# A change to a kernel

A Trainium2 kernel in raw Bass. Each change is traced through the code before it is run; then its result is given, and at the end why.

## The inputs

From the reference program:

~~~python
kernel_name = 'mk_macaron_d2_jaxref_r8_16af80'
~~~

The reference program's inputs, by name, type and shape:

~~~text
L0_attn_x: float32 [4, 1024, 128]
L0_attn_Wqkv: float32 [384, 128]
L0_attn_Wout: float32 [128, 128]
L0_attn_bout: float32 [128]
L0_ffn_router_w: float32 [8, 128]
L0_ffn_expert_bias: float32 [8]
L0_ffn_w1: float32 [8, 256, 128]
L0_ffn_w3: float32 [8, 256, 128]
L0_ffn_w2: float32 [8, 128, 256]
L0_ffn_sw1: float32 [2, 256, 128]
L0_ffn_sw3: float32 [2, 256, 128]
L0_ffn_sw2: float32 [2, 128, 256]
L1_attn_in_proj_weight: float32 [3072, 128]
L1_attn_in_proj_bias: float32 [3072]
L1_attn_out_proj_weight: float32 [128, 1024]
L1_attn_out_proj_bias: float32 [128]
L1_ffn_w_gate: float32 [352, 128]
L1_ffn_w_up: float32 [352, 128]
L1_ffn_w_down: float32 [128, 352]
~~~

## The kernel

This version passes the check below. Parts that the changes do not touch are left out, as marked.

~~~python
import concourse.bass as bass
from concourse import mybir
from contextlib import ExitStack
F32 = mybir.dt.float32
F32R = mybir.dt.float32r
ALU = mybir.AluOpType
ACT = mybir.ActivationFunctionType
AX = mybir.AxisListType
P = 128
D = 128
NT = 32
QT = 4
W = QT * P
NW = NT // QT
# ... lines 15 to 42 left out
    def sb(self, name, shape, dt=F32):
        return self.stack.enter_context(self.nc.sbuf_tensor(f"{self.name}_{name}", shape, dt))
    def ps(self, name, shape, dt=F32):
        return self.stack.enter_context(self.nc.psum_tensor(f"{self.name}_{name}", shape, dt))
    def sem(self, name):
        self.sems.append(self.stack.enter_context(self.nc.semaphore(f"{self.name}_{name}")))
        return self.sems[-1]
def need(engine, sem, n):
    if not isinstance(n, int) or n > 0:
        engine.wait_ge(sem, n)
# ... lines 53 to 67 left out
        last = nc.vector.bn_aggr(mv[:, 2 * k:2 * k + 2], stats[:, 6 * k:6 * k + 6])
# ... lines 69 to 93 left out
    def __init__(self, engine, sem, base=0):
        self.engine, self.sem, self.base, self.n = engine, sem, base, 0
# ... lines 96 to 100 left out
    def done(self, i):
        self.count(i)
        self.last_done()
E_ROUTED, E_SHARED, HID = 8, 2, 256
E_ALL = E_ROUTED + E_SHARED
GU = 2 * HID
HC = HID // P
BIG = 3.0e38
TOKENS = NT * P
SLOT_TILES = 2 * NT + E_ROUTED
FULL_TILES = NT - E_ROUTED + 1
LAST_FIRST_TILE = NT + E_ROUTED - 1
SLOTS = SLOT_TILES * P
ROW = D + 2
QUADS = -(-SLOT_TILES // QT)
PAIRS = SLOT_TILES // 2
RING = 6
ROUND = 2.0 ** 23
class MoeWeights:
    def __init__(self, nc, C, s):
# ... lines 121 to 127 stand in the diff
def moe_stage(nc, C, name, Wt, turn, fp4=None):
    X, ident, xh, xl, rank = C["X"], C["ident"], C["xh"], C["xl"], C["rank"]
    wh, wl, w2, d = Wt.wh, Wt.wl, Wt.w2, C["dram"]
    y_dram, xs_dram = C["y_dram"], C["xs_dram"][turn]
    sent1, sent2, y_sent = C["sent1"], C["sent2"], C["y_sent"]
# ... lines 133 to 135 left out
    tiles_of = lambda q: min(QT, SLOT_TILES - q * QT)
    held = lambda u: sum(tiles_of(q) for q in range(u, QUADS, RING))
    landed = lambda u, n: 16 * (turn * held(u) + min(QT * n, held(u)))
    NCHUNK = E_SHARED * HC
    ND = NW * NCHUNK
    COUNT2, GATES_AT = 6, 6
    with Scope(nc, name) as s:
        XN = s.sb("XN", [P, NT, ROW])
        before, slot_ids = s.sb("before", [P, P]), s.sb("slot_ids", [1, SLOT_TILES])
        ids, restart = s.sb("ids", [P, 2, NT]), s.sb("restart", [P, E_ROUTED * NT])
        raw = s.sb("raw", [P, E_ALL * GU])
        mv = s.sb("mv", [P, NT * 2])
        std, rstd, tmp = s.sb("std", [P, NT]), s.sb("rstd", [P, NT]), s.sb("tmp", [P, 2 * NT])
        L, eq, L2 = s.sb("L", [P, NT, 8]), s.sb("eq", [P, NT, 8]), s.sb("L2", [P, NT, 8])
# ... lines 150 to 153 left out
        cum = [s.sb(f"cum{u}", [P, 8]) for u in range(2)]
        left, left_tiles, from_first, to_last = (s.sb(n, [P, 8]) for n in ("left", "left_tiles", "from_first", "to_last"))
        bounds, owner = s.sb("bounds", [1, 3 * E_ROUTED]), s.sb("owner", [1, SLOT_TILES])
        OWNERS_AT, OWN = (12, 13, 14, 16), SLOT_TILES // 4
        own = s.sb("own", [1, SLOT_TILES], mybir.dt.int32)
# ... lines 159 to 168 stand in the diff
        yq = [s.sb(f"yq{u}", [P, QT, D]) for u in range(RING)]
# ... lines 170 to 175 stand in the diff
        sgu_loaded = s.sem("sgu_loaded")
        gu_loaded, w2_loaded, router_loaded, tables_loaded, padded = (
            s.sem(x) for x in ("gu_loaded", "w2_loaded", "router_loaded", "tables_loaded", "padded"))
        w_high, w_low = s.sem("w_high"), s.sem("w_low")
        var_ready, std_ready, step = s.sem("var_ready"), s.sem("std_ready"), s.sem("step")
        xn_ready, xt_in_psum, high_ready, low_ready, routed, copied = (
            s.sem(x) for x in ("xn_ready", "xt_in_psum", "high_ready", "low_ready", "routed", "copied"))
# ... lines 183 to 185 left out
        gate_ready, up_ready, silu_ready, h_ready, h_used, yT_ready, y_turned, x_updated = (
            s.sem(x) for x in ("gate_ready", "up_ready", "silu_ready", "h_ready", "h_used", "yT_ready", "y_turned", "x_updated"))
        xq_loaded = [s.sem(f"xq_loaded{u}") for u in range(RING)]
        q_turned, q_high, q_low, gu_ready, q_silu, q_h, h_turned, hT_kept, yq_ready, yq_kept = (
            s.sem(x) for x in ("q_turned", "q_high", "q_low", "gu_ready", "q_silu", "q_h", "h_turned", "hT_kept", "yq_ready", "yq_kept"))
# ... lines 191 to 195 left out
        YB = [XN[:, :, :].rearrange("p t c -> p (t c)")[:, 0:NT * D], raw[:, 0:NT * D]]
        wide = lambda t: t[:, :].unsqueeze(2).to_broadcast([P, NT, 8])
        results = [po, tp[1]]
        TURN_AT = (25, 27)
        turned = lambda q: (pm, tp[1], tp[0])[min(q, 2)]
# ... lines 201 to 206 left out
            f_loaded, f_step, f_turned = s.sem("f_loaded"), s.sem("f_step"), s.sem("f_turned")
            F_FIRST, F_STEPS = 10, 8
        g_of, up_of = (lambda i: gu[0][:, i, :]), (lambda i: gu[1][:, i, :])
        with nc.Block() as block:
# ... lines 211 to 217 stand in the diff
                for dst, src in ((before[:, :], "c_before"), (slot_ids[:, :], "c_slot_ids"),
                                 (ids[:, :, :].rearrange("p k t -> p (k t)"), "c_ids"), (restart[:, :], "c_restart")):
                    sp.dma_start(dst, d[src]).then_inc(tables_loaded, 16)
                sp.dma_start(w2[:, E_ROUTED * HC * D:], d["sw2"]).then_inc(w2_loaded, 16)
                sp.dma_start(w2[:, 0:E_ROUTED * HC * D], d["w2"]).then_inc(w2_loaded, 16)
                sp.dma_start(xs_dram, d["c_pad"]).then_inc(padded, 16)
                def load_back(k, parts=range(PARTS)):
                    for part in parts:
                        c = slice(part * NT * D // PARTS, (part + 1) * NT * D // PARTS)
# ... lines 227 to 237 left out
                for q in range(QUADS):
# ... lines 239 to 246 left out
                    rows_of = xs_dram[q * W:q * W + tiles_of(q) * P, :]
                    sp.dma_start(xq[q % RING][:, 0:tiles_of(q), :], rows_of.rearrange("(j p) c -> p j c", p=P)).then_inc(xq_loaded[q % RING], 16)
# ... lines 249 to 253 left out
            @block.gpsimd
            def _(pool):
                g_ = nc.gpsimd
                I32 = mybir.dt.int32
# ... lines 258 to 263 stand in the diff
                pool.wait_ge(tables_loaded, 64)
                g_.tensor_copy(XN[:, :, D:D + 1].bitcast(I32), ids[:, 0, :].unsqueeze(2)).then_inc(tagged, 1)
                g_.memset(XN[:, :, D + 1:D + 2], 1.0).then_inc(tagged, 1)
                pool.wait_ge(tagged, 2)
# ... lines 268 to 274 left out
                for half in range(2):
                    t = slice(half * NT // 2, (half + 1) * NT // 2)
                    pool.wait_ge(sent1[half], HALF1)
                    g_.tensor_copy(XN[:, t, D:D + 1].bitcast(I32), ids[:, 1, t].unsqueeze(2)).then_inc(tagged, 1)
                    g_.tensor_copy(XN[:, t, D + 1:D + 2], g2[:, t].unsqueeze(2)).then_inc(tagged, 1)
                    pool.wait_ge(tagged, 4 + 2 * half)
                    send(1, half, sent2)
                for j in range(SLOT_TILES):
                    q = j // QT
                    pool.wait_ge(yq_kept, j + 1)
                    pool.wait_ge(xq_loaded[q % RING], 16 * (q // RING + 1))
                    g_.indirect_dma_start(y_dram, bass.IndirectOffsetOnAxis(xq[q % RING][:, j % QT, D:D + 1].bitcast(I32), 0),
                                          yq[q % RING][:, j % QT, :], None).then_inc(y_sent[q % RING], 16)
# ... lines 288 to 319 stand in the diff
                        pe.wait_ge(dest_ready, 2)
                    if q == 2:
                        pe.wait_ge(x_updated, NW)
                    if q > 2:
                        pe.wait_ge(q_low, q)
                    for j in range(tiles_of(q)):
                        last = nc.tensor.transpose(turned(q)[:, j * P:(j + 1) * P], xq[q % RING][:, j, 0:D], ident[:, :])
                    last.then_inc(q_turned, 1)
                def gate_up(r, es):
                    q = r // 2
                    pe.wait_ge(q_low, q + 1)
                    if r == 0:
                        pe.wait_ge(silu_ready, ND)
                        pe.wait_ge(w_low, 1 + PIECES)
                    if r == 1:
                        pe.wait_ge(h_ready, ND)
# ... lines 336 to 341 left out
                def turn_hidden(r):
                    pe.wait_ge(q_h, r + 1)
                    need(pe, hT_kept, r)
                    for u in range(2):
                        for c in range(HC):
                            o = (u * HC + c) * P
                            last = nc.tensor.transpose(pm[:, o:o + P], h[r % 2][:, o:o + P], ident[:, :])
                    last.then_inc(h_turned, 1)
                def down(r, es):
                    pe.wait_ge(hT_kept, r + 1)
                    if r == 0:
                        pe.wait_ge(yT_ready, NW)
                    need(pe, yq_kept, 2 * (r - 1))
                    for u in range(2):
                        o = u * P
                        for c in range(HC):
                            last = mm(results[r % 2][:, o:o + P], hT[r % 2][:, u, c, :], w2[:, bass.ds(es[u] * (HC * D) + c * D, D)], start=(c == 0), stop=(c == HC - 1), skip_group_check=True)
# ... lines 359 to 380 stand in the diff
                shared_gate_up(0)
                shared_gate_up(1)
                for n in range(ND):
                    if n == ND - 1:
                        gate_up(0, es[0])
                    shared_down(n)
                    if n + 2 < ND:
                        shared_gate_up(n + 2)
                    if n in (0, COUNT2):
# ... lines 390 to 394 left out
                        mm(pm[:, 0:NT * 8], ones[:, :], cv, start=True, stop=True, skip_group_check=True)
                        mm(pm[:, NT * 8:2 * NT * 8], before[:, :], cv, start=True, stop=True, skip_group_check=True).then_inc(summed, 1)
# ... lines 397 to 413 left out
                if fp4:
                    pe.wait_ge(f_step, 1 + F_STEPS)
                    pe.wait_ge(hT_kept, PAIRS)
                    pe.wait_ge(q_low, QUADS)
                    pe.wait_ge(q_h, PAIRS)
                    for bank, i in ((tp[0], 0), (pm, 1)):
                        for c, (a, k) in enumerate(IC):
                            o = (3 * i + c) * P
                            nc.tensor.transpose(bank[:, a:a + k], fw[0:k, o:o + P], ident[0:k, 0:k])
                    for c, (a, k) in enumerate(IC):
                        a = min(a, INNER - P)
                        last = nc.tensor.transpose(gu[0][:, 0, c * D:(c + 1) * D], fw[:, 6 * P + a:6 * P + a + P], ident[:, :])
                    last.then_inc(f_turned, 1)
            @block.scalar
            def _(act):
                a = nc.scalar
                a.activation(warm_table[:, :], ident[:, 0:1], ACT.Sqrt)
# ... lines 431 to 441 stand in the diff
                        a.activation(wh[:, c], raw[:, c], ACT.Copy).then_inc(w_high, 1)
                def high(q):
                    act.wait_ge(q_turned, q + 1)
                    need(act, gu_ready, 2 * (q - 2) + 2)
                    a.activation(xqh[q % 2][:, 0:tiles_of(q) * P], turned(q)[:, 0:tiles_of(q) * P], ACT.Copy).then_inc(q_high, 1)
                def silu(r):
                    act.wait_ge(gu_ready, r + 1)
                    if r < 2:
                        act.wait_ge(h_ready, ND - 1 + r)
                    need(act, q_h, r - 1)
                    a.activation(sg[r % 2][:, :].rearrange("p (u c) -> p u c", u=2), gu[r % 2][:, :, 0:HID], ACT.Silu).then_inc(q_silu, 1)
# ... lines 453 to 460 left out
                act.wait_ge(routed, NW)
                for n in range(ND):
# ... lines 463 to 465 left out
                    act.wait_ge(gate_ready, n + 1)
                    need(act, h_ready, n - 1)
                    a.activation(sg[n % 2][:, :], g_of(n % 2), ACT.Silu).then_inc(silu_ready, 1)
                    if n in HIGH_AT:
                        act.wait_ge(gu_loaded, 16)
                        c = piece(HIGH_AT.index(n))
                        a.activation(wh[:, c], raw[:, c], ACT.Copy).then_inc(w_high, 1)
                    if n % NCHUNK == 0 and n:
                        w = n // NCHUNK - 1
                        act.wait_ge(h_used, NCHUNK * (w + 1))
                        need(act, y_turned, w)
                        a.activation(yT[:, :], po[:, :], ACT.Copy).then_inc(yT_ready, 1)
# ... lines 478 to 480 left out
                act.wait_ge(h_used, ND)
                act.wait_ge(y_turned, NW - 1)
                a.activation(yT[:, :], po[:, :], ACT.Copy).then_inc(yT_ready, 1)
# ... lines 484 to 492 left out
            def _(dve):
# ... lines 494 to 498 left out
                def normalise(w):
                    for j in range(QT):
                        t = w * QT + j
                        v.tensor_scalar(XN[:, t, 0:D], X[:, t * D:(t + 1) * D], mv[:, 2 * t:2 * t + 1], rstd[:, t:t + 1],
# ... lines 503 to 509 stand in the diff
                    need(dve, h_used, n - 1)
                    v.tensor_tensor(h[n % 2][:, :], sg[n % 2][:, :], up_of(n % 2), ALU.mult).then_inc(h_ready, 1)
                def add_back(w):
                    dve.wait_ge(y_turned, w + 1)
                    xw = X[:, w * W:(w + 1) * W]
                    v.scalar_tensor_tensor(xw, tp[0][:, :], 0.5, xw, ALU.mult, ALU.add).then_inc(x_updated, 1)
# ... lines 516 to 529 stand in the diff
                    st.done(v.tensor_tensor(eq[:, :, :], src[:, :, :], wide(m), ALU.is_equal))
                    st.done(v.tensor_tensor(eq[:, :, :], eq[:, :, :], rankv, ALU.mult))
                    st.done(v.tensor_reduce(r1[:, :], eq[:, :, :], AX.X, ALU.max))
                    v.tensor_tensor(one[:, :, :], eq[:, :, :], wide(r1), ALU.is_equal).then_inc(counted, 1)
                    dve.wait_ge(counted, k + 1)
                def order(k, hidden_at):
                    dve.wait_ge(summed, k + 1)
                    st.done(v.tensor_copy(tot[:, :, :], pm[:, 0:NT * 8].rearrange("p (t e) -> p e t", e=8)))
                    st.done(v.tensor_tensor_scan(incl[:, :], restart[:, :], tot[:, :, :].rearrange("p e t -> p (e t)"), 0.0, ALU.mult, ALU.add))
                    iv = incl[:, :].rearrange("p (e t) -> p e t", e=8)
                    st.count(v.tensor_tensor(pos[:, :, :], iv, tot[:, :, :], ALU.subtract))
# ... lines 541 to 566 left out
                def make_room():
                    iv = incl[:, :].rearrange("p (e t) -> p e t", e=8)
                    st.done(v.tensor_tensor(left[:, :], iv[:, :, NT - 1], tiles[:, :], ALU.subtract))
# ... lines 570 to 572 left out
                def make_bounds():
                    e = lambda i: bounds[0:1, i * E_ROUTED:(i + 1) * E_ROUTED]
                    st.count(v.tensor_copy(e(0), cum[0][0:1, :]))
                    st.count(v.tensor_scalar(e(1), from_first[0:1, :], cum[0][0:1, 7:8], float(P), ALU.add, ALU.add))
                    st.done(v.tensor_scalar(e(2), cum[1][0:1, :], cum[0][0:1, 7:8], float(P * E_ROUTED), ALU.add, ALU.add))
                def owners(part):
                    c = slice(part * OWN, (part + 1) * OWN)
                    below = yq[part][0:1, :, :].rearrange("p j c -> p (j c)")[:, 0:OWN * 3 * E_ROUTED].rearrange("p (j e) -> p j e", e=3 * E_ROUTED)
                    st.done(v.tensor_tensor(below, bounds[:, :].unsqueeze(1).to_broadcast([1, OWN, 3 * E_ROUTED]),
                                            slot_ids[:, c].unsqueeze(2).to_broadcast([1, OWN, 3 * E_ROUTED]), ALU.is_le))
                    st.done(v.tensor_reduce(owner[:, c], below, AX.X, ALU.add))
# ... lines 584 to 603 stand in the diff
                st.done(v.tensor_tensor(L2[:, :, :], L2[:, :, :], L[:, :, :], ALU.add))
                shared_hidden(1)
                order(0, 2)
                shared_hidden(3)
                position(one1, p1, 0)
# ... lines 609 to 612 left out
                v.tensor_tensor(dif[:, :], m2[:, :], m1[:, :], ALU.subtract).then_inc(gap_ready, 1)
# ... lines 614 to 639 left out
                def keep_hidden(r):
                    dve.wait_ge(h_turned, r + 1)
                    need(dve, yq_ready, r - 1)
                    v.tensor_copy(hT[r % 2][:, :, :, :].rearrange("p u c k -> p (u c k)"), pm[:, :]).then_inc(hT_kept, 1)
                def quantise_weights(n):
# ... lines 645 to 659 left out
                    if n == 6:
                        v.scalar_tensor_tensor(fy, fm, MAGIC, fy, ALU.max, ALU.subtract).then_inc(f_step, 1)
# ... lines 662 to 677 left out
                if fp4:
# ... lines 679 to 681 left out
                    v.tensor_copy(fp4.wdT[:, :], gu[0][:, 0, 0:3 * D]).then_inc(f_step, 1)
# ... lines 683 to 711 left out
HALF = INNER // 2
# ... lines 713 to 721 left out
def tail_stage(nc, C, name, Wt, out):
    X, ident, mask16, stats, d = C["X"], C["ident"], C["mask16"], C["stats"], C["dram"]
    wguT, wdT = Wt.wguT, Wt.wdT
    AHEAD = 12
# ... lines 726 to 747 left out
    with Scope(nc, name) as s:
# ... lines 749 to 754 left out
        sg = [s.sb(f"sg{u}", [P, HALF]) for u in range(2)]
        xT, hT = s.sb("xT", [P, TP2 * P]), s.sb("hT", [P, TP2 * 3 * P])
        wh, wl, raw = s.sb("wh", [P, 3 * INNER1], F32R), s.sb("wl", [P, 3 * INNER1], F32R), s.sb("raw", [P, 3 * INNER1])
        wo, bqk, bo = s.sb("wo", [P, CH1 * D]), s.sb("bqk", [P, 2 * CH1]), s.sb("bo", [P, D])
        bv, bvw = s.sb("bv", [P, CH1]), s.sb("bvw", [P, CH1, P])
        xn, xh, xl = s.sb("xn", [P, W]), s.sb("xh", [P, NT * P], F32R), s.sb("xl", [P, NT * P], F32R)
# ... lines 761 to 764 left out
        pm = [s.sb(f"pm{u}", [P, 8, SEQ1, PER]) for u in range(2)]
# ... lines 766 to 773 left out
        x_turned, xT_kept, gated, silu_ready, h_ready, h_turned, hT_kept, down_ready, x_updated = (
            s.sem(x) for x in ("x_turned", "xT_kept", "gated", "silu_ready", "h_ready", "h_turned", "hT_kept", "down_ready", "x_updated"))
# ... lines 776 to 785 left out
        with nc.Block() as block:
            @block.sync
            def _(sp):
# ... lines 789 to 794 left out
                sp.dma_start(bo[:, :], d["out_b"].to_broadcast([P, D])).then_inc(small_loaded, 16)
                for p in range(NP2):
                    c = slice(p * TP2 * D, (p + 1) * TP2 * D)
                    sp.wait_ge(x_updated, NTH[SECOND[p]] + 1)
# ... lines 799 to 801 left out
            def _(pe):
                mm = nc.tensor.matmul
# ... lines 804 to 830 left out
                def gate_up(n, j, c):
# ... lines 832 to 834 left out
                    mm(bank[:, 0:INNER], xT[:, j * P:(j + 1) * P], wguT[:, c, :, :].rearrange("p a k -> p (a k)"), start=True, stop=True).then_inc(gated, 1)
                def turn_h(n, j):
# ... lines 837 to 843 left out
                    last.then_inc(h_turned, 1)
# ... lines 845 to 859 left out
                def queries(i):
# ... lines 861 to 865 left out
                    split3(p4[:, :], slice(r * P, (r + 1) * P), xh[:, xs], xl[:, xs]).then_inc(q_ready, 1)
                def keys(i):
# ... lines 868 to 870 left out
                    split3(p5[:, :], slice(INNER1 + r * P, INNER1 + (r + 1) * P), xh[:, xs], xl[:, xs]).then_inc(k_ready, 1)
# ... lines 872 to 889 left out
                def values(j):
# ... lines 891 to 894 left out
                    split3_rows(p5[:, :], slice(c0, c0 + 512), xh[:, x:x + P], xl[:, x:x + P]).then_inc(v_ready, 1)
# ... lines 896 to 948 left out
            def _(act):
                a_ = nc.scalar
                def normalise(n):
                    p, second = PAIR[n]
                    act.wait_ge(scaled, chain_of(p * TP2, 2 * second) + 1)
                    if n >= 2:
                        need(act, qstep, QSTEPS * quantised(n - 2) - (QSTEPS - SRC_READ))
                    xf = src[n % 2][:, HB:, :].rearrange("p n b -> p (n b)")
                    for j in range(TP2):
                        t = p * TP2 + j
                        a_.activation(xf[:, j * D:(j + 1) * D], X[:, t * D:(t + 1) * D], ACT.Identity,
                                      bias=shift[:, t:t + 1], scale=rstd[:, t:t + 1]).then_inc(xn_ready, 1)
                def keep_x(n):
# ... lines 962 to 964 left out
                    a_.activation(xT[:, :], tf[:, 0:TP2 * P], ACT.Copy).then_inc(xT_kept, 1)
                def silu(n, j, c):
# ... lines 967 to 969 left out
                    a_.activation(sg[i % 2][:, :], gate_bank(n, j, c)[:, 0:HALF], ACT.Silu).then_inc(silu_ready, 1)
                def keep_h(n, j):
                    k = NTH[n]
                    act.wait_ge(h_turned, 2 * k + j + 1)
                    need(act, down_ready, k)
                    a_.activation(hT[:, j * 3 * P:(j + 1) * 3 * P], turn_bank(n, j)[:, 0:3 * P], ACT.Copy).then_inc(hT_kept, 1)
# ... lines 976 to 985 left out
                def keep_weights(j):
                    act.wait_ge(t_ready, j + 1)
                    need(act, pv_ready, j - 1)
                    a_.activation(pt[j % 2][:, :], p4[:, :], ACT.Copy).then_inc(t_kept, 1)
# ... lines 990 to 997 left out
                def keep_weighted(j):
                    act.wait_ge(pv_ready, j + 1)
                    need(act, o_done, j // 2)
                    a_.activation(ab[j % 2][:, :].rearrange("p (a c) -> p a c", a=2), pA[:, :, 0:256], ACT.Copy).then_inc(a_kept, 1)
                def high_rows(w):
                    act.wait_ge(rows_turned, w + 1)
                    a_.activation(xh[:, w * W:(w + 1) * W], p4[:, :], ACT.Copy).then_inc(xh_ready, 1)
# ... lines 1005 to 1007 left out
                for T in TICKS:
                    n, i, even = T // 2, T - AHEAD, T % 2 == 0
                    if T in HIGH_AT:
# ... lines 1011 to 1013 left out
                        a_.activation(wh[:, c], raw[:, c], ACT.Copy).then_inc(high_done, 1)
# ... lines 1015 to 1044 left out
            def _(dve):
# ... lines 1046 to 1071 left out
                def quantise(n, step):
# ... lines 1073 to 1079 left out
                    if step == 0:
                        if x:
                            dve.wait_ge(xn_ready, TP2 * (NTH[n] + 1))
                        if h:
                            dve.wait_ge(h_ready, 4 * (NTH[n - 2] + 1))
# ... lines 1085 to 1101 left out
                def product(n, j, c):
                    i = 4 * NTH[n] + 2 * j + c
                    dve.wait_ge(silu_ready, i + 1)
                    hf = src[n % 2][:, 0:HB, :].rearrange("p n b -> p (n b)")
                    o = j * INNER + c * HALF
                    v.tensor_tensor(hf[:, o:o + HALF], sg[i % 2][:, :], gate_bank(n, j, c)[:, HALF:INNER], ALU.mult).then_inc(h_ready, 1)
                def add_back(n):
# ... lines 1109 to 1111 left out
                    v.scalar_tensor_tensor(xs, tf[:, 0:TP2 * D], 0.5, xs, ALU.mult, ALU.add).then_inc(x_updated, 1)
                def compact(j):
# ... lines 1114 to 1116 left out
                    v.tensor_tensor(md[:, :, :, :], pS[:, :, 0:256].rearrange("p a (n b) -> p a n b", b=PER),
                                    mask16[:, :].unsqueeze(1).unsqueeze(1).to_broadcast([P, 2, QT * SEQ1, PER]), ALU.mult).then_inc(masked, 1)
# ... lines 1119 to 1122 left out
                def subtract_maximum(w):
# ... lines 1124 to 1127 left out
                    v.tensor_tensor(Dc[:, :, :], Cc[:, :, :], wide(mx), ALU.subtract).then_inc(shifted, 1)
# ... lines 1129 to 1141 left out
                def centre_rows(w):
                    need(dve, rows_turned, w)
                    dve.wait_ge(scaled, chain_of(QT * w, 1) + 1)
                    for j in range(QT):
                        t = w * QT + j
                        v.tensor_scalar(xn[:, j * P:(j + 1) * P], X[:, t * D:(t + 1) * D], mv[:, 2 * t:2 * t + 1], rstd[:, t:t + 1],
                                        ALU.subtract, ALU.mult).then_inc(rows_ready, 1)
                def low_rows(w):
                    dve.wait_ge(xh_ready, w + 1)
                    c = slice(w * W, (w + 1) * W)
                    v.tensor_tensor(xl[:, c], p4[:, :], xh[:, c].bitcast(F32), ALU.subtract).then_inc(xl_ready, 1)
                for T in TICKS:
# ... lines 1154 to 1189 left out
                    if T in NORM_AT:
                        w = NORM_AT[T]
                        dve.wait_ge(x_updated, NTH[FIRST[2 * w + 1]] + 1)
# ... lines 1193 to 1200 left out
            def _(pool):
                g_ = nc.gpsimd
# ... lines 1203 to 1220 left out
                def negate(n):
                    u, c = n % 2, slice(0 if n - 2 in PAIR else HB, HB + XB if n in PAIR else HB)
                    pool.wait_ge(qstep, QSTEPS * (quantised(n) - 1) + 2)
                    g_.tensor_scalar(neg[u][:, c], sc[u][:, c], -1.0, None, ALU.mult).then_inc(neg_ready, 1)
                def scale_back(n):
# ... lines 1226 to 1228 left out
                    if n in PAIR:
                        need(pool, x_turned, NTH[n])
                        g_.tensor_tensor(q[:, HB:, :], y[u][:, HB:, :], over_block(neg[u][:, HB:]), ALU.mult).then_inc(xq_ready, 1)
                    if n - 2 in PAIR:
                        need(pool, h_turned, 2 * NTH[n - 2])
                        g_.tensor_tensor(q[:, 0:HB, :], y[u][:, 0:HB, :], over_block(neg[u][:, 0:HB]), ALU.mult).then_inc(hq_ready, 1)
                def low_weights(r):
# ... lines 1236 to 1240 left out
                    g_.tensor_tensor(piece(wl), piece(raw), piece(wh).bitcast(F32), ALU.subtract).then_inc(wl_ready, 1)
                def add_bias(w):
# ... lines 1243 to 1245 left out
                    g_.tensor_tensor(xs, xs, bo[:, :].unsqueeze(1).to_broadcast([P, QT, D]), ALU.add).then_inc(biased, 1)
                def expand(j):
# ... lines 1248 to 1251 left out
                    g_.tensor_tensor(pm[j % 2][:, :, :, :], Pn[:, h0:h0 + 8, :].unsqueeze(3).to_broadcast([P, 8, SEQ1, PER]),
                                     mask16[:, :].unsqueeze(1).unsqueeze(1).to_broadcast([P, 8, SEQ1, PER]), ALU.mult).then_inc(expanded, 1)
                for T in TICKS:
                    n, i, even = T // 2, T - AHEAD, T % 2 == 0
                    some = n in PAIR or n - 2 in PAIR
                    if T == 2:
                        pool.wait_ge(small_loaded, 64)
                        g_.tensor_copy(bvw[:, :, :], bv[:, :].unsqueeze(2).to_broadcast([P, CH1, P])).then_inc(spread, 1)
# ... lines 1260 to 1280 left out
        self.n, self.wh, self.wl = n, s.sb("wh", [P, n], F32R), s.sb("wl", [P, n], F32R)
def attention0_stage(nc, C, name, Wt):
    X, ident, identb, xh, xl = C["X"], C["ident"], C["identb"], C["xh"], C["xl"]
    after_query, identr, rows, headmask = C["after_query"], C["identr"], C["rows"], C["headmask"]
    NG = G0 * BATCH0
    d, wh, wl = C["dram"], Wt.wh, Wt.wl
    with Scope(nc, name) as s:
# ... lines 1288 to 1305 left out
        xn, tp, pv = [Pr[u][:, 0, :] for u in range(2)], [pS[0][:, u * 512:(u + 1) * 512] for u in range(2)], pS[0][:, 0:512]
# ... lines 1307 to 1357 left out
        with nc.Block() as block:
            @block.sync
            def _(sp):
                sp.dma_start(raw, d["qkv_w"]).then_inc(loaded, 16)
                sp.dma_start(bo, d["bout"].to_broadcast([P, D])).then_inc(bo_loaded, 16)
# ... lines 1363 to 1404 left out
            def _(pe):
                mm = nc.tensor.matmul
# ... lines 1407 to 1427 left out
                def buffer_free(kind, G, n):
# ... lines 1429 to 1431 left out
                    if u == 0:
                        pe.wait_ge(v_kept, NW)
# ... lines 1434 to 1550 left out
                pe.wait_ge(xl_ready, NW)
# ... lines 1552 to 1588 left out
            def _(act):
# ... lines 1590 to 1594 left out
                def keep_maximum(G, half):
                    need(act, m_turned, 2 * G + half + 1)
                    need(act, q_masked[half], 128 * G)
                    a.activation(mT[half][:, :], pX[:, :], ACT.Copy).then_inc(m_kept, 1)
                def keep_output(G, half):
                    need(act, pv_done, NJ * G + (NJ if half else 4))
                    need(act, o_turned, 2 * G + half)
                    a.activation(oT[:, :], pO[:, :], ACT.Copy).then_inc(o_kept, 1)
                def keep_batch(sv, half):
                    need(act, fin_turned, 2 * sv + half + 1)
                    a.activation(aT[:, :].rearrange("p (n s b) -> p s n b", s=BATCH0, b=PER)[:, sv:sv + 1, half * 32:half * 32 + 32, :],
                                 pX[:, :].rearrange("p (a n b) -> p a n b", a=1, b=PER), ACT.Copy).then_inc(fin_kept, 1)
# ... lines 1607 to 1629 left out
                def high_rows(w):
                    act.wait_ge(xt_in_psum, w + 1)
                    a.activation(columns(xh, w), source(tp[w % 2]), ACT.Copy).then_inc(xh_ready, 1)
                def keep_values(w):
                    act.wait_ge(v_ready, w + 1)
                    act.wait_ge(ones_set, 1)
                    a.activation(V[:, :, :, :].rearrange("p (s k) h c -> p s k h c", k=KT)[:, :, w, :, 0:DH0],
                                 pv.rearrange("p (s h c) -> p s h c", s=BATCH0, c=DH0), ACT.Copy).then_inc(v_kept, 1)
# ... lines 1638 to 1640 left out
                a.activation(KM[0][:, 1, :], ident[:, 0:1].to_broadcast([P, SEQ0]), ACT.Copy, scale=0.0).then_inc(km_zeroed, 1)
                for w in range(NW):
                    high_rows(w)
                    if w == 1:
                        act.wait_ge(loaded, 16)
                        a.activation(wh[:, :], raw, ACT.Copy).then_inc(w_high, 1)
# ... lines 1647 to 1665 left out
            def _(dve):
# ... lines 1667 to 1684 left out
                def maximum(G, half):
# ... lines 1686 to 1692 left out
                    v.tensor_tensor(mw[:, t, :, 25], m[:, t, :], mw[:, t, :, 24].bitcast(F32), ALU.subtract).then_inc(m_wide, 1)
                def output(G, half):
# ... lines 1695 to 1703 left out
                    v.tensor_tensor(at[:, 4 * half:4 * half + 4, c:c + 32].rearrange("p q (h d) -> p q h d", h=4), o[:, :, :, 0:DH0],
                                    r.unsqueeze(3).to_broadcast([P, 4, 4, DH0]), ALU.mult).then_inc(o_normed, 1)
# ... lines 1706 to 1723 left out
                def normalise(w):
                    need(dve, xt_in_psum, w - 1)
                    for j in range(QT):
                        t = w * QT + j
                        v.tensor_scalar(xn[w % 2][:, j * P:(j + 1) * P], X[:, t * D:(t + 1) * D], mv[:, 2 * t:2 * t + 1], rstd[:, t:t + 1],
                                        ALU.subtract, ALU.mult).then_inc(xn_ready, 1)
# ... lines 1730 to 1768 left out
            def _(pool):
                g_ = nc.gpsimd
# ... lines 1771 to 1781 left out
                xt = X[:, :].rearrange("p (t f) -> p t f", f=D)
# ... lines 1783 to 1790 left out
def build(nc, d, out):
    with Scope(nc, "k") as s:
        BF16 = mybir.dt.bfloat16
        X = s.sb("X", [P, NT * D])
        C = dict(X=X, stats=s.sb("stats", [P, NT * 6]), ident=s.sb("ident", [P, P]), rank=s.sb("rank", [P, E_ROUTED]),
# ... lines 1796 to 1801 left out
        C["y_dram"] = nc.dram_tensor("slot_results", [2 * TOKENS + SLOTS, D], F32).ap()
# ... lines 1803 to 1830 left out
                C["xh"], C["xl"] = t.sb("xh", [P, NT * P], F32R), t.sb("xl", [P, NT * P], F32R)
# ... lines 1832 to 1855 left out
    after = np.where(p[None] > p[:, None], NEG, 0.0).astype(np.float32)
# ... lines 1857 to 1885 left out
~~~

## The check

Each version is built for the chip and then run in the instruction-level simulator with its race detector on. The run must end, and the outputs must be finite and agree with the reference within bounds. A version can fail by a data race, a semaphore race, a deadlock, NaN or inf, wrong values, a read of memory that it has not written, or a refusal by the build. The simulator fills memory that was never written with NaN and refuses most reads of bytes that still belong to an earlier tile. The race detector takes semaphore waits and drains, with what follows from them, as order. Queue order serves between TensorE's matmuls and transposes, except in the row-tile case below; on another engine it does not order a compute instruction's write after an earlier compute instruction's read, whatever the distance. It also counts as data races, when nothing orders them, two engines on one PSUM bank and 32-partition quadrant, reads included; two matmuls from different row tiles of one tiling mode into one bank and quadrant; and two Pool instructions in which different Q7 cores both read or both write the same 16 partitions, the cores being counted from each operand's start partition. A wait on an engine's compute instruction covers its earlier compute instructions. Most reads of SBUF or PSUM bytes last written under another tensor's name are refused, padding included.

## Change 1, to the kernel above

~~~diff
--- before.py
+++ after.py
@@ -121,7 +121,7 @@
         self.nc, self.d = nc, C["dram"]
         self.wh, self.wl = (s.sb(n, [P, E_ALL * GU], F32R) for n in ("wh", "wl"))
         self.w2 = s.sb("w2", [P, E_ALL * HC * D])
-        self.rw, self.rb = s.sb("rw", [P, E_ROUTED]), s.sb("rb", [P, E_ROUTED])
+        self.rw, self.rb = s.sb("rw", [P, 32]), s.sb("rb", [P, E_ROUTED])
 def keep_busy(nc, C, bank, n):
     for _ in range(n):
         nc.tensor.matmul(bank, C["identb"][:, :], C["after_query"][:, :], start=True, stop=True, skip_group_check=True)
@@ -159,10 +159,12 @@
         dest = s.sb("dest", [P, 2, NT], mybir.dt.int32)
         ones = s.sb("ones", [P, P])
         sg = [s.sb(f"sg{u}", [P, W]) for u in range(2)]
-        xt = sg
         h = [s.sb(f"h{u}", [P, W]) for u in range(2)]
         hT = [s.sb(f"hT{u}", [P, 2, HC, P]) for u in range(2)]
+        xt = sg + h
         yT = s.sb("yT", [P, W])
+        score_rows = [yT[:, :], hT[0][:, :, :, :].rearrange("p u c k -> p (u c k)")]
+        router_zeroed, scores_kept, scores_turned = s.sem("router_zeroed"), s.sem("scores_kept"), s.sem("scores_turned")
         xq = [s.sb(f"xq{u}", [P, QT, ROW]) for u in range(RING)]
         xqh = [s.sb(f"xqh{u}", [P, W], F32R) for u in range(2)]
         xql = [s.sb(f"xql{u}", [P, W], F32R) for u in range(2)]
@@ -170,6 +172,10 @@
         gu = [s.ps(f"gu{u}", [P, 2, 512]) for u in range(2)]
         tp = [s.ps(f"tp{u}", [P, 512]) for u in range(2)]
         pm, po = s.ps("pm", [P, 512]), s.ps("po", [P, 512])
+        AHEAD = 3
+        row_bank = lambda w: (tp[0][:, :], tp[1][:, :], gu[0][:, 0, :], gu[0][:, 1, :])[w % (AHEAD + 1)]
+        score_bank = lambda half: gu[1][:, half, :]
+        turned_scores = (pm, po)
         warm_table = s.sb("warm_table", [P, 1])
         PIECES, HIGH_AT, LOW_AT = 4, (9, 10, 11, 12), (15, 17, 19, 21)
         piece = lambda i: slice(i * E_ROUTED * GU // PIECES, (i + 1) * E_ROUTED * GU // PIECES)
@@ -211,7 +217,8 @@
             @block.sync
             def _(sp):
                 nr = E_ROUTED * GU
-                sp.dma_start(Wt.rw[:, :], d["router_w"]).then_inc(router_loaded, 16)
+                sp.wait_ge(router_zeroed, 1)
+                sp.dma_start(Wt.rw[:, 0:E_ROUTED], d["router_w"]).then_inc(router_loaded, 16)
                 sp.dma_start(Wt.rb[:, :], d["router_b"].to_broadcast([P, E_ROUTED])).then_inc(router_loaded, 16)
                 sp.dma_start(raw[:, nr:], d["sgu"]).then_inc(sgu_loaded, 16)
                 sp.dma_start(raw[:, 0:nr], d["gu"]).then_inc(gu_loaded, 16)
@@ -258,6 +265,7 @@
                 def send(k, half, sent):
                     for t in range(half * NT // 2, (half + 1) * NT // 2):
                         g_.indirect_dma_start(xs_dram, bass.IndirectOffsetOnAxis(dest[:, k, t:t + 1], 0), XN[:, t, :], None).then_inc(sent, 16)
+                g_.memset(Wt.rw[:, :], 0.0).then_inc(router_zeroed, 1)
                 g_.memset(ones[:, :], 1.0).then_inc(ones_set, 1)
                 g_.tensor_scalar(from_first[:, :], rank[:, :], -1.0 * P, 1.0 * P * E_ROUTED, ALU.mult, ALU.add).then_inc(experts_set, 1)
                 g_.tensor_scalar(to_last[:, :], rank[:, :], 1.0 * P, -1.0 * P, ALU.mult, ALU.add).then_inc(experts_set, 1)
@@ -288,32 +296,6 @@
             @block.tensor
             def _(pe):
                 mm = nc.tensor.matmul
-                def shared_gate_up(n):
-                    w, i = n // NCHUNK, n % NCHUNK
-                    e, c = E_ROUTED + i // HC, i % HC
-                    o = e * GU + c * P
-                    xw = slice(w * W, (w + 1) * W)
-                    need(pe, silu_ready, n - 1)
-                    for wt, xv, a, b in ((wh, xh, True, False), (wh, xl, False, False), (wl, xh, False, True)):
-                        last = mm(g_of(n % 2), wt[:, o:o + P], xv[:, xw], start=a, stop=b)
-                    last.then_inc(gate_ready, 1)
-                    need(pe, h_ready, n - 1)
-                    for wt, xv, a, b in ((wh, xh, True, False), (wh, xl, False, False), (wl, xh, False, True)):
-                        last = mm(up_of(n % 2), wt[:, o + HID:o + HID + P], xv[:, xw], start=a, stop=b)
-                    last.then_inc(up_ready, 1)
-                def shared_down(n):
-                    w, i = n // NCHUNK, n % NCHUNK
-                    pe.wait_ge(h_ready, n + 1)
-                    if i == 0:
-                        need(pe, yT_ready, w)
-                    o = (E_ROUTED * HC + i) * D
-                    mm(po[:, :], w2[:, o:o + D], h[n % 2][:, :], start=(i == 0), stop=(i == NCHUNK - 1)).then_inc(h_used, 1)
-                def shared_turn(w):
-                    pe.wait_ge(yT_ready, w + 1)
-                    need(pe, x_updated, w)
-                    for j in range(QT):
-                        last = nc.tensor.transpose(tp[0][:, j * P:(j + 1) * P], yT[:, j * P:(j + 1) * P], ident[:, :])
-                    last.then_inc(y_turned, 1)
                 def turn_rows(q):
                     pe.wait_ge(xq_loaded[q % RING], 16 * (q // RING + 1))
                     if q == 0:
@@ -359,22 +341,54 @@
                     last.then_inc(yq_ready, 1)
                 def experts(r):
                     return [pe.value_load(own[0:1, 2 * r + u:2 * r + u + 1], min_val=0, max_val=E_ROUTED - 1) for u in range(2)]
-                pe.wait_ge(router_loaded, 32)
-                for k in range(NW // 2):
-                    for u in range(2):
-                        w = 2 * k + u
-                        need(pe, low_ready, w - 1)
+                def shared_gate_up(n):
+                    w, i = n // NCHUNK, n % NCHUNK
+                    e, c = E_ROUTED + i // HC, i % HC
+                    o = e * GU + c * P
+                    xw = slice(w * W, (w + 1) * W)
+                    need(pe, silu_ready, n - 1)
+                    for wt, xv, a, b in ((wh, xh, True, False), (wh, xl, False, False), (wl, xh, False, True)):
+                        last = mm(g_of(n % 2), wt[:, o:o + P], xv[:, xw], start=a, stop=b)
+                    last.then_inc(gate_ready, 1)
+                    need(pe, h_ready, n - 1)
+                    for wt, xv, a, b in ((wh, xh, True, False), (wh, xl, False, False), (wl, xh, False, True)):
+                        last = mm(up_of(n % 2), wt[:, o + HID:o + HID + P], xv[:, xw], start=a, stop=b)
+                    last.then_inc(up_ready, 1)
+                def shared_down(n):
+                    w, i = n // NCHUNK, n % NCHUNK
+                    pe.wait_ge(h_ready, n + 1)
+                    if i == 0:
+                        need(pe, yT_ready, w)
+                    o = (E_ROUTED * HC + i) * D
+                    mm(po[:, :], w2[:, o:o + D], h[n % 2][:, :], start=(i == 0), stop=(i == NCHUNK - 1)).then_inc(h_used, 1)
+                def shared_turn(w):
+                    pe.wait_ge(yT_ready, w + 1)
+                    need(pe, x_updated, w)
+                    for j in range(QT):
+                        last = nc.tensor.transpose(tp[0][:, j * P:(j + 1) * P], yT[:, j * P:(j + 1) * P], ident[:, :])
+                    last.then_inc(y_turned, 1)
+                def turn_scores(half):
+                    pe.wait_ge(scores_kept, half + 1)
+                    for j in range(QT):
+                        last = nc.tensor.transpose(turned_scores[half][:, j * P:(j + 1) * P], score_rows[half][:, j * P:(j + 1) * P], ident[:, :])
+                    last.then_inc(scores_turned, 1)
+                for w in range(-AHEAD, NW):
+                    if w == 0:
+                        pe.wait_ge(router_loaded, 32)
+                    if w >= 0:
+                        pe.wait_ge(copied, w + 1)
+                        g = 32 * (w % QT)
+                        mm(score_bank(w // QT)[g:g + 32, :], Wt.rw[:, :], xt[w % (AHEAD + 1)][:, :], start=True, stop=True).then_inc(routed, 1)
+                    if w + AHEAD < NW:
+                        need(pe, low_ready, w)
                         for j in range(QT):
-                            t = w * QT + j
+                            t = (w + AHEAD) * QT + j
                             pe.wait_ge(xn_ready, t + 1)
-                            last = nc.tensor.transpose(tp[u][:, j * P:(j + 1) * P], XN[:, t, 0:D], ident[:, :])
+                            last = nc.tensor.transpose(row_bank(w + AHEAD)[:, j * P:(j + 1) * P], XN[:, t, 0:D], ident[:, :])
                         last.then_inc(xt_in_psum, 1)
-                    for u in range(2):
-                        w = 2 * k + u
-                        pe.wait_ge(copied, w + 1)
-                        for j in range(QT):
-                            last = mm(pm[:, (w * QT + j) * 8:(w * QT + j) * 8 + 8], xt[u][:, j * P:(j + 1) * P], Wt.rw[:, :], start=True, stop=True)
-                        last.then_inc(routed, 1)
+                    if w == QT + 1:
+                        turn_scores(0)
+                turn_scores(1)
                 pe.wait_ge(low_ready, NW)
                 pe.wait_ge(w_low, 1)
                 pe.wait_ge(w2_loaded, 32)
@@ -431,11 +445,14 @@
                 act.wait_ge(var_ready, 1)
                 a.activation(std[:, :], tmp[:, 0:NT], ACT.Sqrt).then_inc(std_ready, 1)
                 for w in range(NW):
-                    u = w % 2
                     act.wait_ge(xt_in_psum, w + 1)
-                    need(act, routed, w - 1)
-                    a.activation(xt[u][:, :], tp[u][:, :], ACT.Copy).then_inc(copied, 1)
-                    a.activation(xh[:, w * W:(w + 1) * W], tp[u][:, :], ACT.Copy).then_inc(high_ready, 1)
+                    need(act, routed, w - AHEAD)
+                    a.activation(xt[w % (AHEAD + 1)][:, :], row_bank(w), ACT.Copy).then_inc(copied, 1)
+                    a.activation(xh[:, w * W:(w + 1) * W], row_bank(w), ACT.Copy).then_inc(high_ready, 1)
+                    if w in (QT, NW - 1):
+                        half = w // QT if w == NW - 1 else 0
+                        act.wait_ge(routed, QT * (half + 1))
+                        a.activation(score_rows[half], score_bank(half), ACT.Copy).then_inc(scores_kept, 1)
                     if w == 3:
                         act.wait_ge(sgu_loaded, 16)
                         c = slice(E_ROUTED * GU, E_ALL * GU)
@@ -503,7 +520,7 @@
                                         ALU.subtract, ALU.mult).then_inc(xn_ready, 1)
                 def rest(w):
                     dve.wait_ge(high_ready, w + 1)
-                    v.tensor_tensor(xl[:, w * W:(w + 1) * W], tp[w % 2][:, :], xh[:, w * W:(w + 1) * W].bitcast(F32), ALU.subtract).then_inc(low_ready, 1)
+                    v.tensor_tensor(xl[:, w * W:(w + 1) * W], row_bank(w), xh[:, w * W:(w + 1) * W].bitcast(F32), ALU.subtract).then_inc(low_ready, 1)
                 def shared_hidden(n):
                     dve.wait_ge(silu_ready, n + 1)
                     dve.wait_ge(up_ready, n + 1)
@@ -516,14 +533,25 @@
                 def low_weights(c, k):
                     dve.wait_ge(w_high, k)
                     v.tensor_tensor(wl[:, c], raw[:, c], wh[:, c].bitcast(F32), ALU.subtract).then_inc(w_low, 1)
-                normalise(0)
-                normalise(1)
+                for w in range(AHEAD):
+                    normalise(w)
                 for w in range(NW):
                     rest(w)
-                    if w + 2 < NW:
-                        normalise(w + 2)
+                    if w + AHEAD < NW:
+                        normalise(w + AHEAD)
                     if w == 5:
                         low_weights(slice(E_ROUTED * GU, E_ALL * GU), 1)
+                def low(q):
+                    dve.wait_ge(q_high, q + 1)
+                    c = slice(0, tiles_of(q) * P)
+                    v.tensor_tensor(xql[q % 2][:, c], turned(q)[:, c], xqh[q % 2][:, c].bitcast(F32), ALU.subtract).then_inc(q_low, 1)
+                def hidden(r):
+                    dve.wait_ge(q_silu, r + 1)
+                    if r < 2:
+                        dve.wait_ge(h_used, ND - 1 + r)
+                    need(dve, h_turned, r - 1)
+                    v.tensor_tensor(h[r % 2][:, :].rearrange("p (u c) -> p u c", u=2), sg[r % 2][:, :].rearrange("p (u c) -> p u c", u=2),
+                                    gu[r % 2][:, :, HID:GU], ALU.mult).then_inc(q_h, 1)
                 rankv = rank[:, :].unsqueeze(1).to_broadcast([P, NT, 8])
                 def largest(src, m, one, k):
                     st.done(v.tensor_reduce(m[:, :], src[:, :, :], AX.X, ALU.max))
@@ -584,20 +612,11 @@
                     if part == 3:
                         st.done(v.tensor_copy(own[:, :], owner[:, :]))
                         v.tensor_scalar(own[:, :], own[:, :], E_ROUTED - 1, None, ALU.bitwise_and).then_inc(owners_ready, 1)
-                def low(q):
-                    dve.wait_ge(q_high, q + 1)
-                    c = slice(0, tiles_of(q) * P)
-                    v.tensor_tensor(xql[q % 2][:, c], turned(q)[:, c], xqh[q % 2][:, c].bitcast(F32), ALU.subtract).then_inc(q_low, 1)
-                def hidden(r):
-                    dve.wait_ge(q_silu, r + 1)
-                    if r < 2:
-                        dve.wait_ge(h_used, ND - 1 + r)
-                    need(dve, h_turned, r - 1)
-                    v.tensor_tensor(h[r % 2][:, :].rearrange("p (u c) -> p u c", u=2), sg[r % 2][:, :].rearrange("p (u c) -> p u c", u=2),
-                                    gu[r % 2][:, :, HID:GU], ALU.mult).then_inc(q_h, 1)
-                dve.wait_ge(routed, NW)
-                st.done(v.tensor_tensor(L[:, :, :], pm[:, 0:NT * 8].rearrange("p (t e) -> p t e", e=8),
-                                        Wt.rb[:, :].unsqueeze(1).to_broadcast([P, NT, 8]), ALU.add))
+                for half in range(2):
+                    dve.wait_ge(scores_turned, half + 1)
+                    st.done(v.tensor_tensor(L[:, half * NT // 2:(half + 1) * NT // 2, :].rearrange("p (g j) e -> p g j e", g=QT),
+                                            turned_scores[half][:, :].rearrange("p (j g e) -> p g j e", j=QT, g=QT)[:, :, :, 0:E_ROUTED],
+                                            Wt.rb[:, :].unsqueeze(1).unsqueeze(1).to_broadcast([P, QT, QT, E_ROUTED]), ALU.add))
                 largest(L, m1, one1, 0)
                 shared_hidden(0)
                 st.done(v.tensor_scalar(L2[:, :, :], one1[:, :, :], -BIG, None, ALU.mult))
~~~

### Trace

1. The diff, hunk by hunk.
 - `rw` widens from `[P, E_ROUTED]` to `[P, 32]`.
 - `xt` becomes `sg + h` (four buffers). New `score_rows` sits on `yT` and `hT[0]`, with three new semaphores.
 - `AHEAD = 3`. `row_bank` rotates over tp[0], tp[1] and gu[0]'s two banks. `score_bank(half)` is gu[1][:, half, :]. `turned_scores` is (pm, po).
 - SP waits on `router_zeroed`, then loads `rw[:, 0:8]`. Pool's first instruction zeroes `rw`.
 - PE: shared helpers move down. The router now has `rw` as stationary operand and `xt` as moving operand, then `turn_scores`.
 - ACT: new banks, `routed` distance AHEAD, and score copies at w = 4 and w = 7.
 - DVE: `rest` uses `row_bank`, three `normalise` calls run ahead, `low`/`hidden` move up, and L is filled in two halves.

2. Router weights. Does anything read columns 8 to 31 of `rw` unwritten, or race the load? Pool memsets all 32 columns and increments `router_zeroed`. SP waits for 1 before its DMA, and PE waits `router_loaded` 32, which covers both SP loads. Columns 8 to 31 are zero, so the unused score rows are finite.

3. Row banks, PE against readers.
 - At loop value w, PE transposes row w+3 into bank (w+3)%4, last used by row w-1, after `need(pe, low_ready, w)`.
 - w = -3, -2, -1, 0 fill banks 0 to 3 with no wait. w = 1 puts row 4 in bank 0 after `low_ready` 1; w = 4 puts row 7 in bank 3 after `low_ready` 4.
 - `low_ready` w means `rest(w-1)` has finished. That follows `high_ready` w, which follows both ACT reads of that bank.
 - ACT and DVE never share the bank at once, because `rest(w)` waits `high_ready` w+1. No bank conflict here.

4. `xt` reuse. ACT writes `xt[w % 4]` after `need(act, routed, w - AHEAD)`. At w = 4 this needs `routed` 1, so matmul 0 has finished reading `xt[0]`; at w = 7 it needs 4. `h` as `xt[2]` and `xt[3]` is next written by `shared_hidden` on DVE, after `scores_turned` 2, hence after `scores_kept` 2 and `routed` 8. `sg` is next written after `act.wait_ge(routed, NW)`. Ordered.

5. Could the engines deadlock?
 - DVE normalises 0, 1, 2, so PE fills rows 0 to 2. ACT copies row 0, PE runs matmul 0, and then wants `xn_ready` 16 for row 3.
 - DVE supplies that after `rest(0)`, which needs only `high_ready` 1, given by ACT.
 - At w = 4 ACT increments `copied` to 5 and `high_ready` to 5, then waits `routed` 4. PE's matmul 3 needs `copied` 4, already met. The transposes issued before it need at most row 5, whose `low_ready` is 2.
 - PE at w = 5 needs `copied` 6, given after ACT's score copy, then waits `scores_kept` 1, already given.
 - At w = 7 ACT posts `copied` 8, then waits `routed` 8. PE's matmul 7 needs only `copied` 8, and `turn_scores(1)` comes after it.
 - `low_weights` at w = 5 needs `w_high` 1, from ACT at w = 3. The loop drains.

6. Score matmul legality. The stationary operand is 128 by 32 and the moving one 128 by 512, so the output is 32 partitions by 512 fp32, one bank. It starts at g = 0, 32, 64 or 96, and the Trainium skill's tensor-engine page allows an output to start at those partitions as column tiles. K = 128 uses all rows, so there are no different row tiles. `start=True` clears bits only in the written quadrant of that bank, and each output is a single matmul.

7. Score banks and their later users. ACT reads gu[1][:, 0, :] after `routed` 4, while PE writes gu[1][:, 1, :], a different bank. `shared_gate_up(0)` and `(1)` overwrite both banks as `up_of`, but PE has then passed `scores_kept` 2 in `turn_scores(1)`. gu[0] is covered by `pe.wait_ge(low_ready, NW)`.

8. `yT` and `hT[0]` as score rows. ACT writes all 512 columns of each before PE transposes them. The next write to `yT` is ACT's, after `h_used`, which PE posts after those transposes. `hT[0]` is rewritten by `keep_hidden` after `h_turned`, which also comes later. po is next written by `shared_down(0)`, after `h_ready` 1, which DVE issues after both L additions. pm is next written in the counting block, whose waits are left out and are not judged.

9. Index meaning, step by step.
 - `xt` for row w holds tile 4w+j in columns j*128 onward.
 - Matmul w writes partitions 32*(w%4)+e, so with g = w%4 the score row is (g, e) and the column is (j, token).
 - `turn_scores` transposes block j into columns j*128, so column j*128 + g*32 + e on partition p is expert e's score for token p of tile 16*half + 4g + j.

10. Does the L addition read it so? The output is `rearrange("p (g j) e -> p g j e", g=QT)`: its first free dim is g (tile step 4), its second j (step 1). The input is `rearrange("p (j g e) -> p j g e", j=QT, g=QT)`: its first free dim is j (step 128), its second g (step 32). The instruction pairs positions, so output (a, b), tile 4a+b, receives input j = a, g = b, tile 4b+a. For a = 0, b = 1 in half 0, L for tile 1 receives tile 4's scores. Both dims are 4, so no shape check can notice.

11. Does anything undo the swap? `largest(L, m1, one1, 0)`, `order` and `position` use tile order directly, and `send` scatters `XN[:, t, :]` by `dest[:, k, t]`. Only a = b survives, 4 tiles per half, 8 of 32. The other 24 tiles are sent to experts chosen for different tokens, with those tokens' gates. The broadcast bias is the same for all tiles and does not hide it.

12. Remaining places. `rw` grows by 96 bytes per partition. DVE takes one PSUM tensor per addition. `low` and `hidden` only change place in the source.

13. Weighing. The printed orders close the waits, banks and reuse, so the run should end with finite numbers. The swapped tile indices are certain on every schedule and misroute three quarters of the tokens. The forecast is finite but wrong outputs.

Verdict before the run: it gives wrong values (chance of passing: 4 in 100).

### Result

The version passed the check.

## Why change 1 passed

A near version deadlocked:

~~~text
DeadlockException: Deadlock detected!
simulate(): machine quiescent with 22 timeline(s) still parked — deadlock:
  core 0 I-150: parked on SemWait { wait: SyncWait { sync_type: semaphore, id: 114, ant_name: Some("m1_router_zeroed"), wait_mode: sem_ge_imm, wait_value: Some(1), wait_reg: None }, receive_overhead_ns: 0 }
  core 0 I-215: parked on SemWait { wait: SyncWait { sync_type: semaphore, id: 121, ant_name: Some("m1_tables_loaded"), wait_mode: sem_ge_imm, wait_value: Some(64), wait_reg: None }, receive_overhead_ns: 35 }
[cut]
~~~

From that version to this one:

~~~diff
--- before.py
+++ after.py
@@ -266,4 +266,5 @@
                     for t in range(half * NT // 2, (half + 1) * NT // 2):
                         g_.indirect_dma_start(xs_dram, bass.IndirectOffsetOnAxis(dest[:, k, t:t + 1], 0), XN[:, t, :], None).then_inc(sent, 16)
+                g_.memset(Wt.rw[:, :], 0.0).then_inc(router_zeroed, 1)
                 g_.memset(ones[:, :], 1.0).then_inc(ones_set, 1)
                 g_.tensor_scalar(from_first[:, :], rank[:, :], -1.0 * P, 1.0 * P * E_ROUTED, ALU.mult, ALU.add).then_inc(experts_set, 1)
~~~

The easiest place to break is the chain that starts the router. `rw` is now 32 columns wide, but the load fills only `Wt.rw[:, 0:E_ROUTED]`, while the matmul takes all of `Wt.rw[:, :]`. SP therefore begins with `sp.wait_ge(router_zeroed, 1)`, and Pool's added line `g_.memset(Wt.rw[:, :], 0.0).then_inc(router_zeroed, 1)` both fills the padding and supplies the only printed increment of that semaphore. Pool reaches it without waiting, ahead of its own `pool.wait_ge(tables_loaded, 64)`, so the chain has no cycle. PE then waits for `router_loaded` 32, behind both loads.

The near version differs by that one line. Its message shows I-150 parked on `m1_router_zeroed` at 1, likely SP. I-215 is parked on `m1_tables_loaded` at 64, likely Pool: the four table loads stand after SP's wait and were never issued. The deciding rule, from the code and the message, is that a wait whose increment is never issued parks its engine and everything fed by it.

The score layout also holds. Column `j*128 + g*32 + e` carries tile `4g + j` of the half, and the addition reads it with `"p (j g e) -> p g j e"`, the same g-then-j order as the L slice. What the unwritten padding would do with both memset and wait gone is not run.

On a chip. No chip run of this version is shown, and a pass in the simulator leaves that open.

The trace in hindsight. Step 10 went wrong by misquoting. It gave the input view as `rearrange("p (j g e) -> p j g e", j=QT, g=QT)`, but the printed line is `rearrange("p (j g e) -> p g j e", j=QT, g=QT)`. The letters after the arrow permute the view, so output (a, b), tile 4a+b, receives g = a, j = b, which is column b*128 + a*32 + e. By step 9's own correct mapping that is tile 4a+b again. For a = 0, b = 1 the column is 128 + e: tile 1, not tile 4. Copying the line as printed would have shown this before the run.

Step 11's 24 misrouted tiles, and step 13's certain fault, follow only from that misquotation and are false; the passing version has no such swap. Step 2 did trace the memset, the wait and the load correctly, and so closed the risk that the near version exposes. Step 13's expectation that the run would end with finite numbers rested on that and held.

To carry over. When a change packs results into a new layout, copy the rearrange strings exactly as printed and carry one off-diagonal index through writer and reader, since equal dims let no shape check help. When a padded operand's zero-fill also signals a load, check that the increment is issued before anything that depends on that load.
